# A change to a kernel

A Trainium2 kernel in raw Bass. Each change is traced through the code before it is run; then its result is given, and at the end why.

## The inputs

From the reference program:

~~~python
kernel_name = 'mk_adaln_attn_ffn_d1_seqx_r8_3f3c92'
~~~

The reference program's inputs, by name, type and shape:

~~~text
x: float32 [8, 128, 512]
itok_B_3_7: int32 [8]
itok_B_0_2: int32 [8]
L0_cond_weight: float32 [8, 512, 512]
L0_attn_Wq: float32 [512, 512]
L0_attn_Wk: float32 [512, 128]
L0_attn_Wv: float32 [512, 128]
L0_attn_Wo: float32 [512, 512]
L0_attn_cos: float32 [512, 16]
L0_attn_sin: float32 [512, 16]
L0_cond2_W: float32 [512, 512]
L0_cond2_lora_A: float32 [5, 512, 32]
L0_cond2_lora_B_w: float32 [512, 32]
L0_ffn_W_base: float32 [512, 512]
L0_ffn_b_base: float32 [512]
L0_ffn_W_router: float32 [8, 512]
L0_ffn_A: float32 [8, 16, 512]
L0_ffn_B: float32 [8, 512, 16]
~~~

## The kernel

This version passes the check below. Parts that the changes do not touch are left out, as marked.

~~~python
from contextlib import ExitStack
import concourse.bass as bass
from concourse import mybir
ALU = mybir.AluOpType
ACT = mybir.ActivationFunctionType
AX_X = mybir.AxisListType.X
AX_XY = mybir.AxisListType.XY
F32 = mybir.dt.float32
F32R = mybir.dt.float32r
U32 = mybir.dt.uint32
I32 = mybir.dt.int32
P = 128
MASKED = -3.0e38
def build_program(nc, x, x_t, cond_ids, lora_ids, cond_w_t, w_q, w_kv, w_o, cos, sin, w2, lora_a, lora_b,
                  base_t, base_bias, router_t, experts_a_t, experts_b, out):
    BATCH, T, D = x.shape
    assert T == P
    KT = D // P
    HD = cos.shape[1]
    KV = w_kv.shape[1] // 2
    GROUPS = KV // HD
    PER = D // KV
    HEADS = GROUPS * PER
    PAIRS = GROUPS // 2
    TILE = 2 * HD
    assert KV == P and TILE == 32 and PAIRS == 4 and PER == 4
    EXPERTS = router_t.shape[1]
    RANK = experts_a_t.shape[1] // EXPERTS
    LR = lora_a.shape[2]
    GATES = EXPERTS + EXPERTS * RANK
    NCOND, NLORA = cond_w_t.shape[0], lora_a.shape[0]
    QK = D + KV
    QKV = D + 2 * KV
    FFN = GATES + D
    HALF = FFN // 2
    LEFT = D - HALF
    SCORE_SCALE = float(HD) ** -0.5
    LORA_SCALE = 16 / 32
    MOE_SCALE = 32 / 16
    with ExitStack() as ctx:
        def sb(name, shape, dt=F32):
            return ctx.enter_context(nc.sbuf_tensor(name, shape, dt))
        def sem(name):
            return ctx.enter_context(nc.semaphore(name))
        assert P // LR == 4
        LOW_X, LOW_B, LOW_A = 1, 2, 3
        class Pair:
            def __init__(self, hi, lo):
                self.hi, self.lo = hi, lo
        def pair(name, shape):
            return Pair(sb(name + "_hi", shape, F32R), sb(name + "_lo", shape, F32R))
        bank = [ctx.enter_context(nc.psum_tensor(f"bank{i}", [P, 512], F32)) for i in range(8)]
        s_ps = bank[0:4]
        c_ps, d_ps, x_ps, y_ps = bank[4:8]
        SIDE = slice(D - P, D)
        qkv_w = pair("qkv_w", [P, KT, QKV])
        fused_w = pair("fused_w", [P, KT, FFN])
        lora_g = sb("lora_g", [P, FFN], F32R)
        cond_raw = sb("cond_raw", [P, KT, D])
        cond_w = pair("cond_w", [P, KT, D])
        a_raw = sb("a_raw", [P, KT, LR])
        bias_row = sb("bias_row", [P, D])
        ids = sb("ids", [1, 2 * BATCH], I32)
        shared = sb("shared", [P, 2 * KT * FFN], F32R)
        def part(at, size):
            return shared[:, at:at + KT * size].rearrange("p (k n) -> p k n", k=KT)
        ffn_w = Pair(part(0, FFN), part(KT * FFN, FFN))
        o_w = Pair(part(0, D), part(KT * D, D))
        moe_b = Pair(shared[:, 2 * KT * D:2 * KT * D + D], shared[:, 2 * KT * D + D:2 * KT * D + 2 * D])
        late = sb("late", [P, 2 * KT * D], F32R)
        w2_w = Pair(*(late[:, n * KT * D:(n + 1) * KT * D].rearrange("p (k n) -> p k n", k=KT) for n in range(2)))
        split = lambda n: late[:, n * D:(n + 1) * D].rearrange("p (k n) -> p k n", k=KT)
        ctx_t = Pair(split(0), split(1))
        x1_t = Pair(split(2), split(3))
        lora_aw = late[:, 4 * D:5 * D].rearrange("p (k a r) -> p k a r", k=KT, r=LR)
        hidden_t = Pair(late[:, 5 * D:5 * D + P], late[:, 5 * D + P:5 * D + 2 * P])
        low_t = late[:, 5 * D + 2 * P:5 * D + 3 * P]
        lora_b_raw = sb("lora_b_raw", [P, KT, LR])
        lora_bw = pair("lora_bw", [P, KT, P // LR, LR])
        stage_a = sb("stage_a", [P, KT * QKV])
        stage_b = sb("stage_b", [P, KT * D])
        stage_c = sb("stage_c", [P, D])
        ident = sb("ident", [P, P])
        causal = sb("causal", [P, P])
        later = sb("later", [P, P])
        later_r = sb("later_r", [P, P], F32R)
        ident_r = sb("ident_r", [P, P], F32R)
        own_e = sb("own_e", [P, 2])
        own_p = sb("own_p", [P, PER])
        own_max = sb("own_max", [P, 2])
        pick_max = [sb(f"pick_max{e}", [P, P], F32R) for e in range(2)]
        rope_cos = sb("rope_cos", [P, HD])
        rope_sin = sb("rope_sin", [P, HD])
        expert_no = sb("expert_no", [P, EXPERTS])
        xt_raw = sb("xt_raw", [P, KT, P])
        xt = pair("xt", [P, KT, P])
        turn = sb("turn", [P, D])
        c_t = pair("c_t", [P, KT, P])
        rope_a = sb("rope_a", [P, QK])
        rope_b = sb("rope_b", [P, QK])
        qk = rope_b
        q_t = [pair(f"q_t{i}", [P, PER, P]) for i in range(2)]
        k_pad = [pair(f"k_pad{i}", [P, 2, P]) for i in range(2)]
        v_ones = [[sb(f"v_ones{i}{e}", [P, PAIRS, 2, HD]) for e in range(2)] for i in range(2)]
        waited = sb("waited", [1, PER])
        thrown = sb("thrown", [P, 2, PAIRS, 2, P])
        neg_max = sb("neg_max", [P, PAIRS, 2 * PER])
        max_cols = sb("max_cols", [P, PAIRS, 4, 2 * PER])
        max_rows = sb("max_rows", [P, PER, P], F32R)
        probs_e = [stage_a, sb("probs_1", [P, KT * D])]
        probs_t = [[t[:, j * D:(j + 1) * D] for j in range(PAIRS)] for t in probs_e]
        turned = [sb(f"turned{e}", [P, D // TILE, 2, HD]) for e in range(2)]
        inv_sum = sb("inv_sum", [P, 2, D // TILE])
        scaled = sb("scaled", [P, D // TILE, 2, HD])
        ctx_n = sb("ctx_n", [P, D])
        x_nat = sb("x_nat", [P, D])
        x1 = sb("x1", [P, D])
        x1_bias = sb("x1_bias", [P, D])
        gates = sb("gates", [P, GATES])
        top = sb("top", [P, 8])
        top_at = sb("top_at", [P, 8], U32)
        top_no = sb("top_no", [P, 2])
        neg_top = sb("neg_top", [P, 1])
        top_less = sb("top_less", [P, 2])
        top_exp = sb("top_exp", [P, 2])
        top_sum = sb("top_sum", [P, 1])
        top_inv = sb("top_inv", [P, 1])
        top_w = sb("top_w", [P, 2])
        pick = sb("pick", [P, 2, EXPERTS])
        gate = sb("gate", [P, EXPERTS])
        hidden = sb("hidden", [P, EXPERTS * RANK])
        out_sb = sb("out_sb", [P, D])
        ids_in, tables_in, bias_in = sem("ids_in"), sem("tables_in"), sem("bias_in")
        cond_in, xt_in, x_in, a_in = sem("cond_in"), sem("xt_in"), sem("x_in"), sem("a_in")
        qkv_in = [sem(f"qkv_in{k}") for k in range(KT)]
        cond_first_in = [sem(f"cond_first_in{k}") for k in range(KT)]
        o_in, w2_in, ffn_in, b_in, lb_in = sem("o_in"), sem("w2_in"), sem("ffn_in"), sem("b_in"), sem("lb_in")
        out_free = sem("out_free")
        zeroed, tables_made, owns_made, sin_signed = (sem("zeroed"), sem("tables_made"), sem("owns_made"),
                                                      sem("sin_signed"))
        qkv_hi, o_hi, w2_hi, ffn_hi, b_hi = sem("qkv_hi"), sem("o_hi"), sem("w2_hi"), sem("ffn_hi"), sem("b_hi")
        qkv_lo, o_lo, w2_lo, ffn_lo, b_lo = sem("qkv_lo"), sem("o_lo"), sem("w2_lo"), sem("ffn_lo"), sem("b_lo")
        lb_hi, lb_lo, fused, fused_hi, fused_lo = (sem("lb_hi"), sem("lb_lo"), sem("fused"), sem("fused_hi"),
                                                   sem("fused_lo"))
        cond_hi, cond_lo, cond_lo_first, xt_hi, xt_lo = (sem("cond_hi"), sem("cond_lo"), sem("cond_lo_first"),
                                                         sem("xt_hi"), sem("xt_lo"))
        a_hi, a_lo = sem("a_hi"), sem("a_lo")
        c_done, c_copied, ct_done, ct_hi, ct_lo = (sem("c_done"), sem("c_copied"), sem("ct_done"), sem("ct_hi"),
                                                   sem("ct_lo"))
        q_done, kv_done, rope_q, rope_k, qk_ready, v_ready = (sem("q_done"), sem("kv_done"), sem("rope_q"),
                                                              sem("rope_k"), sem("qk_ready"), sem("v_ready"))
        qkt_done, q_hi, q_lo, k_hi, k_lo = sem("qkt_done"), sem("q_hi"), sem("q_lo"), sem("k_hi"), sem("k_lo")
        scored, maxed, max_split, max_t, max_spread = (sem("scored"), sem("maxed"), sem("max_split"), sem("max_t"),
                                                       sem("max_spread"))
        scored_t, exped, ctx_done = sem("scored_t"), sem("exped"), sem("ctx_done")
        ctx_turned, inverted, ctx_scaled, ctx_normed, ctx_hi, ctx_lo = (
            sem("ctx_turned"), sem("inverted"), sem("ctx_scaled"), sem("ctx_normed"), sem("ctx_hi"), sem("ctx_lo"))
        attn_done, x1_ready, x1b_ready = sem("attn_done"), sem("x1_ready"), sem("x1b_ready")
        x1t_done, x1t_hi, x1t_lo = sem("x1t_done"), sem("x1t_hi"), sem("x1t_lo")
        low_done, low_hi, low_lo = sem("low_done"), sem("low_hi"), sem("low_lo")
        gates_done, gating, top_exped, x_base_added, hidden_ready = (
            sem("gates_done"), sem("gating"), sem("top_exped"), sem("x_base_added"), sem("hidden_ready"))
        ht_done, ht_hi, ht_lo, ffn_done, out_ready = (sem("ht_done"), sem("ht_hi"), sem("ht_lo"), sem("ffn_done"),
                                                      sem("out_ready"))
        FUSED = 2 * (KT + 1)
        fused_cols = (slice(0, HALF), slice(HALF, FFN))
        fused_ps = lambda n: (c_ps, x_ps)[n % 2][:, 0:HALF]
        four_times = lambda t: t[:, :, :].unsqueeze(2).broadcast_to([P, KT, P // LR, LR])
        f32 = lambda ap: ap.bitcast(F32)
        flat = lambda t: t[:, :, :].rearrange("p a b -> p (a b)")
        ROUNDS = range(-1, BATCH + 2)
        batch = lambda b: 0 <= b < BATCH
        tile_rows = lambda j: slice(j * TILE, (j + 1) * TILE)
        block = ctx.enter_context(nc.Block())
        @block.sync
        def _(sp):
            def load_condition(g):
                n = sp.value_load(ids[0:1, g:g + 1], min_val=0, max_val=NCOND - 1)
                if g == 1:
                    sp.wait_ge(cond_lo_first, KT)
                else:
                    sp.wait_ge(cond_lo, KT * (g - 1))
                sp.wait_ge(xt_lo, g)
                sp.dma_start(cond_raw[:, :, :],
                             cond_w_t[bass.ds(n, 1), :, :].rearrange("a (k p) o -> p (a k) o", p=P)
                             ).then_inc(cond_in, 16)
                sp.dma_start(xt_raw[:, :, :], x_t[g:g + 1, :, :].rearrange("a (k p) s -> p (a k) s", p=P)
                             ).then_inc(xt_in, 16)
            def load_batch(b):
                n = sp.value_load(ids[0:1, b + BATCH:b + BATCH + 1], min_val=0, max_val=NLORA - 1)
                if b > 0:
                    sp.wait_ge(a_lo, b)
                sp.dma_start(a_raw[:, :, :], lora_a[bass.ds(n, 1), :, :].rearrange("a (k p) r -> p (a k) r", p=P)
                             ).then_inc(a_in, 16)
                if b > 0:
                    sp.wait_ge(x1_ready, b)
                sp.dma_start(x_nat[:, :], x[b:b + 1, :, :].rearrange("a s d -> s (a d)")).then_inc(x_in, 16)
            def store(q):
                sp.wait_ge(out_ready, q + 1)
                sp.dma_start(out[q:q + 1, :, :].rearrange("a s d -> s (a d)"), out_sb[:, :]).then_inc(out_free, 16)
            def first_loads():
                sp.dma_start(ids[0:1, 0:BATCH], cond_ids.rearrange("(a n) -> a n", a=1)).then_inc(ids_in, 16)
                sp.dma_start(ids[0:1, BATCH:2 * BATCH], lora_ids.rearrange("(a n) -> a n", a=1)).then_inc(ids_in, 16)
                sp.dma_start(xt_raw[:, :, :], x_t[0:1, :, :].rearrange("a (k p) s -> p (a k) s", p=P)
                             ).then_inc(xt_in, 16)
                stage_qkv = stage_a[:, :].rearrange("p (k n) -> p k n", k=KT)
                for k in range(KT):
                    sp.dma_start(stage_qkv[:, k, D:QKV], w_kv[k * P:(k + 1) * P, :]).then_inc(qkv_in[k], 16)
                sp.wait_ge(ids_in, 32)
                n = sp.value_load(ids[0:1, 0:1], min_val=0, max_val=NCOND - 1)
                for k in range(KT):
                    sp.dma_start(cond_raw[:, k:k + 1, :], cond_w_t[bass.ds(n, 1), k * P:(k + 1) * P, :]
                                 .rearrange("a p o -> p a o")).then_inc(cond_first_in[k], 16)
                for k in range(KT):
                    sp.dma_start(stage_qkv[:, k, 0:D], w_q[k * P:(k + 1) * P, :]).then_inc(qkv_in[k], 16)
                sp.dma_start(rope_cos[:, :], cos[0:P, :]).then_inc(tables_in, 16)
                sp.dma_start(rope_sin[:, :], sin[0:P, :]).then_inc(tables_in, 16)
                for k in range(KT):
                    sp.dma_start(stage_b[:, k * D:(k + 1) * D], w2[k * P:(k + 1) * P, :]).then_inc(w2_in, 16)
                sp.dma_start(lora_b_raw[:, :, :], lora_b.rearrange("(k p) r -> p k r", p=P)).then_inc(lb_in, 16)
            def later_weights():
                sp.wait_ge(qkv_lo, KT)
                stage_ffn = stage_a[:, 0:KT * FFN].rearrange("p (k n) -> p k n", k=KT)
                for src, at in ((router_t, 0), (experts_a_t, EXPERTS), (base_t, GATES)):
                    sp.dma_start(stage_ffn[:, :, at:at + src.shape[1]], src.rearrange("(k p) n -> p k n", p=P)
                                 ).then_inc(ffn_in, 16)
                sp.dma_start(bias_row[:, :], base_bias.partition_broadcast(P)).then_inc(bias_in, 16)
                sp.dma_start(stage_c[:, :], experts_b).then_inc(b_in, 16)
                sp.wait_ge(w2_lo, KT)
                sp.dma_start(stage_b[:, :].rearrange("p (k n) -> p k n", k=KT),
                             w_o.rearrange("(k p) n -> p k n", p=P)).then_inc(o_in, 16)
            first_loads()
            for t in ROUNDS:
                f, q, g = t + 1, t - 2, t + 2
                if batch(f) and batch(g):
                    load_condition(g)
                if t == -1:
                    later_weights()
                if batch(q):
                    store(q)
                if batch(t):
                    load_batch(t)
            sp.wait_ge(out_free, 16 * (BATCH + 1))
        @block.gpsimd
        def _(pool):
            def tables():
                pool.memset(ident[:, :], 0.0).then_inc(zeroed, 1)
                pool.memset(causal[:, :], 0.0).then_inc(zeroed, 1)
                pool.memset(later[:, :], 0.0).then_inc(zeroed, 1)
                pool.wait_ge(zeroed, 3)
                pool.affine_select(out=ident[:, :], in_=ident[:, :], compare_op=ALU.not_equal, fill=1.0, base=0,
                                   pattern=[[-1, P]], channel_multiplier=1).then_inc(tables_made, 1)
                pool.affine_select(out=causal[:, :], in_=causal[:, :], compare_op=ALU.is_ge, fill=MASKED,
                                   base=0, pattern=[[-1, P]], channel_multiplier=1).then_inc(tables_made, 1)
                pool.affine_select(out=later[:, :], in_=later[:, :], compare_op=ALU.is_ge, fill=MASKED,
                                   base=0, pattern=[[1, P]], channel_multiplier=-1).then_inc(tables_made, 1)
                for i in range(2):
                    for e in range(2):
                        pool.memset(v_ones[i][e][:, :, 1, :], 1.0).then_inc(zeroed, 1)
                pool.memset(max_cols[:, :, 2:4, :], 0.0).then_inc(zeroed, 1)
                pool.iota(expert_no[:, :], [[1, EXPERTS]], base=0, channel_multiplier=0,
                          allow_small_or_imprecise_dtypes=True).then_inc(zeroed, 1)
                pool.memset(out_sb[:, :], 0.0).then_inc(out_free, 16)
            def split_xt(g):
                pool.wait_ge(xt_hi, g + 1)
                pool.tensor_tensor(xt.lo[:, :, :], xt_raw[:, :, :], f32(xt.hi[:, :, :]), ALU.subtract
                                   ).then_inc(xt_lo, 1)
            def split_condition(g, k):
                pool.wait_ge(cond_hi, KT * g + k + 1)
                pool.tensor_tensor(cond_w.lo[:, k, :], cond_raw[:, k, :], f32(cond_w.hi[:, k, :]), ALU.subtract
                                   ).then_inc(cond_lo, 1)
            def split_output():
                for k in range(KT):
                    pool.wait_ge(o_hi, k + 1)
                    pool.tensor_tensor(o_w.lo[:, k, :], stage_b[:, k * D:(k + 1) * D], f32(o_w.hi[:, k, :]),
                                       ALU.subtract).then_inc(o_lo, 1)
            def split_a(b):
                pool.wait_ge(a_hi, b + 1)
                pool.tensor_tensor(lora_aw[:, :, LOW_A, :], a_raw[:, :, :], f32(lora_aw[:, :, 0, :]), ALU.subtract
                                   ).then_inc(a_lo, 1)
            def add_rotated(f, multiplied, at, w):
                pool.wait_ge(multiplied, f + 1)
                pool.tensor_tensor(qk[:, at:at + w], rope_a[:, at:at + w], rope_b[:, at:at + w], ALU.add
                                   ).then_inc(qk_ready, 1)
            def add_bias(r):
                if r == 0:
                    pool.wait_ge(bias_in, 16)
                pool.wait_ge(x1_ready, r + 1)
                if r > 0:
                    pool.wait_ge(out_ready, r)
                pool.tensor_tensor(x1_bias[:, :], x1[:, :], bias_row[:, :], ALU.add).then_inc(x1b_ready, 1)
            tables()
            split_xt(0)
            for t in ROUNDS:
                f, r, g = t + 1, t - 1, t + 2
                prep = batch(f) and batch(g)
                if t == 1:
                    split_output()
                if prep:
                    split_condition(g, 0)
                    split_condition(g, 1)
                if batch(r):
                    split_a(r)
                if prep:
                    split_condition(g, 2)
                if batch(f):
                    add_rotated(f, rope_k, D, KV)
                    add_rotated(f, rope_q, 0, D)
                if prep:
                    split_condition(g, 3)
                    split_xt(g)
                if batch(r):
                    add_bias(r)
        @block.scalar
        def _(act):
            def copy(out, in_, scale=1.0):
                return nc.scalar.activation(out, in_, ACT.Copy, scale=scale)
            def split_xt(g):
                act.wait_ge(xt_in, 16 * (g + 1))
                copy(flat(xt.hi), flat(xt_raw)).then_inc(xt_hi, 1)
            def split_condition(g, ks):
                for k in ks:
                    if g == 0:
                        act.wait_ge(cond_first_in[k], 16)
                    else:
                        act.wait_ge(cond_in, 16 * g)
                    copy(cond_w.hi[:, k, :], cond_raw[:, k, :]).then_inc(cond_hi, 1)
            def split_qkv():
                for k in range(KT):
                    act.wait_ge(qkv_in[k], 32)
                    copy(qkv_w.hi[:, k, :], stage_a[:, k * QKV:(k + 1) * QKV]).then_inc(qkv_hi, 1)
            def split_second():
                act.wait_ge(w2_in, 16 * KT)
                for k in range(KT):
                    copy(w2_w.hi[:, k, :], stage_b[:, k * D:(k + 1) * D]).then_inc(w2_hi, 1)
                act.wait_ge(lb_in, 16)
                copy(lora_bw.hi[:, :, :, :], four_times(lora_b_raw)).then_inc(lb_hi, 1)
            def split_ffn():
                act.wait_ge(ffn_in, 48)
                for k in range(KT):
                    copy(ffn_w.hi[:, k, :], stage_a[:, k * FFN:(k + 1) * FFN]).then_inc(ffn_hi, 1)
            def split_fused(n):
                act.wait_ge(fused, n + 1)
                to = lora_g[:, fused_cols[n % 2]] if n < 2 else fused_w.hi[:, n // 2 - 1, fused_cols[n % 2]]
                copy(to, fused_ps(n)).then_inc(fused_hi, 1)
            def split_output():
                act.wait_ge(o_in, 16)
                act.wait_ge(fused, FUSED)
                for k in range(KT):
                    copy(o_w.hi[:, k, :], stage_b[:, k * D:(k + 1) * D]).then_inc(o_hi, 1)
                act.wait_ge(b_in, 16)
                copy(moe_b.hi, stage_c[:, :]).then_inc(b_hi, 1)
            def split_a(b):
                act.wait_ge(a_in, 16 * (b + 1))
                copy(lora_aw[:, :, 0:LOW_A, :], a_raw[:, :, :].unsqueeze(2).broadcast_to([P, KT, LOW_A, LR])
                     ).then_inc(a_hi, 1)
            def exp_top(q):
                act.wait_ge(gating, 6 * q + 4)
                nc.scalar.activation(top_exp[:, :], top_less[:, :], ACT.Exp).then_inc(top_exped, 1)
            def copy_c(f):
                act.wait_ge(c_done, f + 1)
                copy(turn[:, :], y_ps[:, :]).then_inc(c_copied, 1)
            def split_hidden(q):
                act.wait_ge(ht_done, q + 1)
                copy(hidden_t.hi, d_ps[:, SIDE]).then_inc(ht_hi, 1)
            def split_c(f):
                act.wait_ge(ct_done, f + 1)
                copy(flat(c_t.hi), y_ps[:, :]).then_inc(ct_hi, 1)
            def split_context(r):
                act.wait_ge(ctx_normed, r + 1)
                copy(flat(ctx_t.hi), ctx_n[:, :]).then_inc(ctx_hi, 1)
            def copy_v(f):
                act.wait_ge(kv_done, f + 1)
                if f == 0:
                    act.wait_ge(zeroed, 9)
                v = d_ps[:, KV:2 * KV].rearrange("s (j e d) -> s j e d", e=2, d=HD)
                for e in range(2):
                    copy(v_ones[f % 2][e][:, :, 0, :], v[:, :, e, :]).then_inc(v_ready, 1)
            def split_qk(f):
                act.wait_ge(qkt_done, f + 1)
                if f == 0:
                    act.wait_ge(owns_made, 3)
                for e in range(2):
                    copy(k_pad[f % 2].hi[:, e, :], d_ps[:, SIDE], own_e[:, e:e + 1]).then_inc(k_hi, 1)
                copy(flat(q_t[f % 2].hi), y_ps[:, :], SCORE_SCALE).then_inc(q_hi, 1)
            def exp_scores(t, e):
                if t == 0 and e == 0:
                    act.wait_ge(ffn_lo, KT)
                if t > 0:
                    act.wait_ge(ctx_done, 2 * t - 1 + e)
                for j in range(PAIRS):
                    act.wait_ge(scored_t, 8 * t + PAIRS * e + j + 1)
                    nc.scalar.activation(probs_t[e][j], s_ps[j][:, :], ACT.Exp).then_inc(exped, 1)
            def split_x1(r):
                act.wait_ge(x1t_done, r + 1)
                copy(flat(x1_t.hi), x_ps[:, :]).then_inc(x1t_hi, 1)
            def split_low(r):
                act.wait_ge(low_done, r + 1)
                copy(low_t, y_ps[:, 0:P], LORA_SCALE).then_inc(low_hi, 1)
# ... lines 400 to 412 left out
                    split_fused(0)
                if batch(f):
                    split_c(f)
                if t == -1:
                    split_second()
                if prep:
                    split_condition(g, range(KT))
                    split_xt(g)
                if t == 0:
                    split_fused(1)
                    split_fused(2)
                    split_fused(3)
                if batch(f):
                    copy_v(f)
                if batch(r):
                    split_context(r)
                if t == -1:
                    split_ffn()
                if t == 0:
                    split_fused(4)
                if batch(t):
                    exp_scores(t, 0)
                if t == 0:
                    split_fused(5)
                if batch(f):
                    split_qk(f)
                if batch(r):
                    split_x1(r)
                if t == 0:
                    split_fused(6)
                    split_fused(7)
                if batch(t):
                    exp_scores(t, 1)
                if t == 0:
                    split_fused(8)
                    split_fused(9)
                    split_output()
                if batch(r):
                    split_low(r)
                if batch(t):
                    split_a(t)
        @block.vector
        def _(dve):
            def low_of(lo, value, hi):
                return nc.vector.tensor_tensor(lo, value, f32(hi), ALU.subtract)
            def owns():
                dve.wait_ge(tables_made, 1)
                nc.vector.tensor_reduce(own_e[:, :], ident[:, :].rearrange("r (j e d) -> r e j d", e=2, d=HD), AX_XY,
                                        ALU.add).then_inc(owns_made, 1)
                nc.vector.tensor_reduce(own_p[:, :], ident[:, :].rearrange("r (a p e) -> r p a e", p=PER, e=2), AX_XY,
                                        ALU.add).then_inc(owns_made, 1)
                nc.vector.tensor_reduce(own_max[:, :],
                                        ident[:, :].rearrange("r (j i e) -> r e j i", i=TILE // 2, e=2)
                                        [:, :, :, 0:2 * PER], AX_XY, ALU.add).then_inc(owns_made, 1)
                dve.wait_ge(owns_made, 3)
                for e in range(2):
                    nc.vector.tensor_copy(pick_max[e][:, :], own_max[:, e:e + 1].broadcast_to([P, P])
                                          ).then_inc(owns_made, 1)
                dve.wait_ge(tables_made, 3)
                nc.vector.tensor_copy(ident_r[:, :], ident[:, :]).then_inc(owns_made, 1)
                nc.vector.tensor_copy(later_r[:, :], later[:, :]).then_inc(owns_made, 1)
            def split_first():
                for k in range(KT):
                    dve.wait_ge(cond_hi, k + 1)
                    low_of(cond_w.lo[:, k, :], cond_raw[:, k, :], cond_w.hi[:, k, :]).then_inc(cond_lo_first, 1)
                for k in range(KT):
                    dve.wait_ge(qkv_hi, k + 1)
                    low_of(qkv_w.lo[:, k, :], stage_a[:, k * QKV:(k + 1) * QKV], qkv_w.hi[:, k, :]
                           ).then_inc(qkv_lo, 1)
                dve.wait_ge(tables_in, 32)
                nc.vector.tensor_scalar(rope_sin[:, 0:HD // 2], rope_sin[:, 0:HD // 2], -1.0, None, ALU.mult
                                        ).then_inc(sin_signed, 1)
            def split_second():
                for k in range(KT):
                    dve.wait_ge(w2_hi, k + 1)
                    low_of(w2_w.lo[:, k, :], stage_b[:, k * D:(k + 1) * D], w2_w.hi[:, k, :]).then_inc(w2_lo, 1)
                dve.wait_ge(lb_hi, 1)
                low_of(lora_bw.lo[:, :, :, :], four_times(lora_b_raw), lora_bw.hi[:, :, :, :]).then_inc(lb_lo, 1)
            def split_ffn():
                for k in range(KT):
                    dve.wait_ge(ffn_hi, k + 1)
                    low_of(ffn_w.lo[:, k, :], stage_a[:, k * FFN:(k + 1) * FFN], ffn_w.hi[:, k, :]
                           ).then_inc(ffn_lo, 1)
            def split_fused(n):
                dve.wait_ge(fused_hi, n + 1)
                cols = fused_cols[n % 2]
                if n < 2:
                    rows = slice(LOW_B * LR, (LOW_B + 1) * LR)
                    low_of(lora_g[rows, cols], fused_ps(n)[rows, :], lora_g[rows, cols]).then_inc(fused_lo, 1)
                else:
                    low_of(fused_w.lo[:, n // 2 - 1, cols], fused_ps(n), fused_w.hi[:, n // 2 - 1, cols]
                           ).then_inc(fused_lo, 1)
            def split_experts():
                dve.wait_ge(b_hi, 1)
                low_of(moe_b.lo, stage_c[:, :], moe_b.hi).then_inc(b_lo, 1)
            def maxima(t, p):
                dve.wait_ge(scored, PER * t + (2 if p < 2 else PER))
                if t > 0 or p > 1:
                    dve.wait_ge(maxed, HEADS * t + 2 * PAIRS * (p - 1))
                nc.vector.memset(waited[0:1, p:p + 1], 0.0)
                for j in range(PAIRS):
                    for e in range(2):
                        at = (p % 2) * 2 * P + e * P
                        nc.vector.tensor_tensor_reduce(thrown[:, p % 2, j, e, :], s_ps[j][:, at:at + P], causal[:, :], -1.0,
                                                       -MASKED, ALU.add, ALU.min,
                                                       neg_max[:, j, 2 * p + e:2 * p + e + 1]).then_inc(maxed, 1)
            def split_maxima(t):
                if t > 0:
                    dve.wait_ge(max_t, t)
                dve.wait_ge(maxed, HEADS * (t + 1))
                nc.vector.tensor_copy(max_cols[:, :, 0, :].bitcast(F32R), neg_max[:, :, :]).then_inc(max_split, 1)
                dve.wait_ge(max_split, 2 * t + 1)
                nc.vector.tensor_tensor(max_cols[:, :, 1, :], neg_max[:, :, :], max_cols[:, :, 0, :], ALU.subtract
                                        ).then_inc(max_split, 1)
            def spread_maxima(t):
                if t == 0:
                    dve.wait_ge(owns_made, 7)
                if t > 0:
                    dve.wait_ge(scored_t, 8 * t)
                dve.wait_ge(max_t, t + 1)
                nc.vector.tensor_tensor(max_rows[:, :, :], x_ps[:, SIDE].unsqueeze(1).broadcast_to([P, PER, P]),
                                        own_p[:, :].unsqueeze(2).broadcast_to([P, PER, P]), ALU.mult
                                        ).then_inc(max_spread, 1)
            def turn_context(r, e):
                dve.wait_ge(ctx_done, 2 * r + e + 1)
                if r > 0:
                    dve.wait_ge(ctx_scaled, 2 * r - 1 + e)
                nc.vector.transpose(turned[e][:, :, :, :].rearrange("q b s d -> q (b s d)"), (c_ps, d_ps)[e][:, :]
                                    ).then_inc(ctx_turned, 1)
            def scale_context(r, e):
                dve.wait_ge(ctx_turned, 2 * r + e + 1)
                nc.vector.reciprocal(inv_sum[:, e, :], turned[e][:, :, 1, 0]).then_inc(inverted, 1)
                dve.wait_ge(inverted, 2 * r + e + 1)
                if r > 0:
                    dve.wait_ge(ctx_normed, r)
                nc.vector.tensor_tensor(scaled[:, :, e, :], turned[e][:, :, 0, :],
                                        inv_sum[:, e, :].unsqueeze(2).broadcast_to([P, D // TILE, HD]), ALU.mult
                                        ).then_inc(ctx_scaled, 1)
            def turn_back(r):
                dve.wait_ge(ctx_scaled, 2 * (r + 1))
                if r > 0:
                    dve.wait_ge(ctx_lo, r)
                nc.vector.transpose(ctx_n[:, :], scaled[:, :, :, :].rearrange("q b e d -> q (b e d)")
                                    ).then_inc(ctx_normed, 1)
            def split_context(r):
                dve.wait_ge(ctx_hi, r + 1)
                low_of(flat(ctx_t.lo), ctx_n[:, :], flat(ctx_t.hi)).then_inc(ctx_lo, 1)
            def split_c(f):
                dve.wait_ge(ct_hi, f + 1)
                low_of(flat(c_t.lo), y_ps[:, :], flat(c_t.hi)).then_inc(ct_lo, 1)
            def rotate(f, src, at, n):
                half = HD // 2
                head = lambda tile, at: tile[:, at:at + n * HD].rearrange("s (h d) -> s h d", d=HD)
                tab = lambda tile, lo, w: tile[:, lo:lo + w].unsqueeze(1).broadcast_to([P, n, w])
                nc.vector.tensor_tensor(head(rope_a, at), head(src, 0), tab(rope_cos, 0, HD), ALU.mult)
                for to, frm in ((0, half), (half, 0)):
                    last = nc.vector.tensor_tensor(head(rope_b, at)[:, :, to:to + half],
                                                   head(src, 0)[:, :, frm:frm + half],
                                                   tab(rope_sin, to, half), ALU.mult)
                return last
            def rotate_q(f):
                dve.wait_ge(q_done, f + 1)
                if f == 0:
                    dve.wait_ge(sin_signed, 1)
                else:
                    dve.wait_ge(qkt_done, f)
                rotate(f, y_ps, 0, D // HD).then_inc(rope_q, 1)
            def rotate_k(f):
                dve.wait_ge(v_ready, 2 * (f + 1))
                if f == 0:
                    dve.wait_ge(sin_signed, 1)
                else:
                    dve.wait_ge(qkt_done, f)
                rotate(f, d_ps, D, GROUPS).then_inc(rope_k, 1)
            def split_qk(f):
                dve.wait_ge(k_hi, 2 * (f + 1))
                for e in range(2):
                    nc.vector.scalar_tensor_tensor(k_pad[f % 2].lo[:, e, :], d_ps[:, SIDE], own_e[:, e:e + 1],
                                                   f32(k_pad[f % 2].hi[:, e, :]), ALU.mult, ALU.subtract
                                                   ).then_inc(k_lo, 1)
                dve.wait_ge(q_hi, f + 1)
                nc.vector.scalar_tensor_tensor(flat(q_t[f % 2].lo), y_ps[:, :], SCORE_SCALE,
                                               f32(flat(q_t[f % 2].hi)), ALU.mult, ALU.subtract).then_inc(q_lo, 1)
            def add_x(r):
                dve.wait_ge(attn_done, r + 1)
                dve.wait_ge(x_in, 16 * (r + 1))
                if r > 0:
                    dve.wait_ge(x1b_ready, r)
                nc.vector.tensor_tensor(x1[:, :], x_ps[:, :], x_nat[:, :], ALU.add).then_inc(x1_ready, 1)
            def split_x1(r):
                dve.wait_ge(x1t_hi, r + 1)
                low_of(flat(x1_t.lo), x_ps[:, :], flat(x1_t.hi)).then_inc(x1t_lo, 1)
            def split_low(r):
                dve.wait_ge(low_hi, r + 1)
                rows = slice(LOW_X * LR, (LOW_X + 1) * LR)
                nc.vector.scalar_tensor_tensor(low_t[rows, :], y_ps[rows, 0:P], LORA_SCALE, f32(low_t[rows, :]),
                                               ALU.mult, ALU.subtract).then_inc(low_lo, 1)
            def choose_experts(q):
# ... lines 611 to 613 left out
                dve.wait_ge(gating, n + 1)
                nc.vector.tensor_reduce(neg_top[:, :], gates[:, 0:EXPERTS], AX_X, ALU.max, negate=True
                                        ).then_inc(gating, 1)
                nc.vector.max(top[:, :], gates[:, 0:EXPERTS]).then_inc(gating, 1)
# ... lines 618 to 623 left out
            def add_x_base(q):
                dve.wait_ge(x1b_ready, q + 1)
                nc.vector.tensor_tensor(x1_bias[:, 0:LEFT], c_ps[:, GATES:HALF], x1_bias[:, 0:LEFT], ALU.add
                                        ).then_inc(x_base_added, 1)
            def gate_hidden(q):
# ... lines 629 to 645 left out
                nc.vector.tensor_tensor(hidden[:, :].rearrange("s (e n) -> s e n", n=RANK),
                                        gates[:, EXPERTS:GATES].rearrange("s (e n) -> s e n", n=RANK),
                                        gate[:, :].unsqueeze(2).broadcast_to([P, EXPERTS, RANK]), ALU.mult
                                        ).then_inc(hidden_ready, 1)
            def split_hidden(q):
                dve.wait_ge(ht_hi, q + 1)
                low_of(hidden_t.lo, d_ps[:, SIDE], hidden_t.hi).then_inc(ht_lo, 1)
            def add_out(q):
                dve.wait_ge(ffn_done, q + 1)
                dve.wait_ge(x_base_added, q + 1)
                dve.wait_ge(out_free, 16 * (q + 1))
                nc.vector.tensor_tensor(out_sb[:, LEFT:], x_ps[:, 0:HALF], x1_bias[:, LEFT:], ALU.add)
                nc.vector.tensor_tensor(out_sb[:, 0:LEFT], x_ps[:, HALF:D], x1_bias[:, 0:LEFT], ALU.add
                                        ).then_inc(out_ready, 1)
            owns()
            split_first()
            for t in ROUNDS:
# ... lines 663 to 666 left out
                if batch(t):
                    if t == 0:
                        dve.wait_ge(tables_made, 2)
                    maxima(t, 0)
                if batch(q):
# ... lines 672 to 718 left out
                if t == -1:
                    split_ffn()
                if batch(r):
                    split_x1(r)
                if t == 0:
                    split_fused(6)
                    split_fused(7)
                    split_fused(8)
                    split_fused(9)
                    split_experts()
                if batch(r):
                    split_low(r)
        @block.tensor
        def _(pe):
            def with_high(out, lhs, rhs, cols):
                for k in range(KT):
                    nc.tensor.matmul(out, lhs.hi[:, k, :], rhs.hi[:, k, cols], start=(k == 0), stop=False)
                    nc.tensor.matmul(out, lhs.hi[:, k, :], rhs.lo[:, k, cols], start=False, stop=False)
            def with_low(out, lhs, rhs, cols, last=True):
                for k in range(KT):
                    mm = nc.tensor.matmul(out, lhs.lo[:, k, :], rhs.hi[:, k, cols], start=False,
                                          stop=(last and k == KT - 1))
                return mm
            def transposes(out, tile):
                for k in range(KT):
                    mm = nc.tensor.transpose(out[:, k * P:(k + 1) * P], tile[:, k * P:(k + 1) * P], ident[:, :])
                return mm
            passes = lambda a, b: ((a.hi, b.hi), (a.hi, b.lo), (a.lo, b.hi))
            def score(t, p):
                if p == 0:
                    pe.wait_ge(k_lo, 2 * (t + 1))
                    pe.wait_ge(q_lo, t + 1)
                    if t > 0:
                        pe.wait_ge(exped, 8 * t)
                elif p == 2:
                    pe.wait_ge(maxed, HEADS * t + HEADS // 2)
                at = (p % 2) * 2 * P
                for n, (query, key) in enumerate(passes(q_t[t % 2], k_pad[t % 2])):
                    for j in range(PAIRS):
                        mm = nc.tensor.matmul(s_ps[j][:, at:at + 2 * P], query[tile_rows(j), p, :],
                                              key[tile_rows(j), :, :], start=(n == 0), stop=(n == 2))
                mm.then_inc(scored, 1)
            def transpose_maxima(t):
                pe.wait_ge(max_split, 2 * (t + 1))
                if t == 0:
                    pe.wait_ge(fused_lo, 4)
                if t > 1:
                    pe.wait_ge(out_ready, t - 1)
                nc.tensor.transpose(x_ps[:, SIDE], max_cols[:, :, :, :].rearrange("t j i h -> t (j i h)"), ident[:, :]
                                    ).then_inc(max_t, 1)
            def score_t(t, e):
                if e == 0:
                    pe.wait_ge(maxed, HEADS * (t + 1))
                    if t == 0:
                        pe.wait_ge(owns_made, 7)
                for j in range(PAIRS):
                    if e == 1:
                        pe.wait_ge(exped, 8 * t + j + 1)
                    nc.tensor.matmul(s_ps[j][:, :], ident_r[:, :], later_r[:, :].unsqueeze(1).broadcast_to([P, PER, P]),
                                     start=True, stop=False)
                for key, query in passes(k_pad[t % 2], q_t[t % 2]):
                    for j in range(PAIRS):
                        nc.tensor.matmul(s_ps[j][:, :], key[tile_rows(j), e, :], query[tile_rows(j), :, :],
                                         start=False, stop=False)
                if e == 0:
                    pe.wait_ge(max_spread, t + 1)
                for j in range(PAIRS):
                    nc.tensor.matmul(s_ps[j][:, :], pick_max[e][tile_rows(j), :], max_rows[tile_rows(j), :, :],
                                     start=False, stop=True).then_inc(scored_t, 1)
            def context(r, e):
                if e == 0:
                    pe.wait_ge(v_ready, 2 * (r + 1))
                    if r > 0:
                        pe.wait_ge(x_base_added, r)
                elif r > 0:
                    pe.wait_ge(ht_lo, r)
                for j in range(PAIRS):
                    pe.wait_ge(exped, 8 * r + PAIRS * e + j + 1)
                    mm = nc.tensor.matmul((c_ps, d_ps)[e][tile_rows(j), :], v_ones[r % 2][e][:, j, :, :], probs_t[e][j],
                                          start=True, stop=True)
                mm.then_inc(ctx_done, 1)
            def condition(f):
                pe.wait_ge(xt_hi, f + 1)
                pe.wait_ge(xt_lo, f + 1)
                for k in range(KT):
                    if f == 0:
                        pe.wait_ge(cond_lo_first, k + 1)
                    else:
                        pe.wait_ge(cond_lo, KT * (f - 1) + k + 1)
                    nc.tensor.matmul(y_ps[:, :], xt.hi[:, k, :], cond_w.hi[:, k, :], start=(k == 0), stop=False)
                    nc.tensor.matmul(y_ps[:, :], xt.hi[:, k, :], cond_w.lo[:, k, :], start=False, stop=False)
                    mm = nc.tensor.matmul(y_ps[:, :], xt.lo[:, k, :], cond_w.hi[:, k, :], start=False,
                                          stop=(k == KT - 1))
                mm.then_inc(c_done, 1)
            def transpose_c(f):
                pe.wait_ge(c_copied, f + 1)
                if f == 0:
                    pe.wait_ge(tables_made, 1)
                transposes(y_ps, turn).then_inc(ct_done, 1)
            def project_q(f):
                pe.wait_ge(ct_lo, f + 1)
                if f == 0:
                    pe.wait_ge(qkv_lo, KT)
                with_high(y_ps[:, :], c_t, qkv_w, slice(0, D))
                with_low(y_ps[:, :], c_t, qkv_w, slice(0, D)).then_inc(q_done, 1)
            def project_kv(f):
                if f > 1:
                    pe.wait_ge(ctx_turned, 2 * (f - 1))
                with_high(d_ps[:, 0:2 * KV], c_t, qkv_w, slice(D, QKV))
                with_low(d_ps[:, 0:2 * KV], c_t, qkv_w, slice(D, QKV)).then_inc(kv_done, 1)
            def transpose_qk(f):
                pe.wait_ge(qk_ready, 2 * (f + 1))
                nc.tensor.transpose(d_ps[:, SIDE], qk[:, D:QK], ident[:, :])
                transposes(y_ps, qk).then_inc(qkt_done, 1)
            def project_out(r):
                pe.wait_ge(o_lo, KT)
                pe.wait_ge(ctx_hi, r + 1)
                if batch(r + 1):
                    pe.wait_ge(max_spread, r + 2)
                elif r > 0:
                    pe.wait_ge(out_ready, r)
                with_high(x_ps[:, :], ctx_t, o_w, slice(0, D))
                pe.wait_ge(ctx_lo, r + 1)
                with_low(x_ps[:, :], ctx_t, o_w, slice(0, D)).then_inc(attn_done, 1)
            def transpose_x1(r):
                pe.wait_ge(x1_ready, r + 1)
                transposes(x_ps, x1).then_inc(x1t_done, 1)
            def project_low(r):
# ... lines 847 to 852 left out
                for k in range(KT):
                    for rows in (x1_t.hi, x1_t.lo):
                        mm = nc.tensor.matmul(y_ps[:, 0:P], lora_aw[:, k, :, :].rearrange("p a r -> p (a r)"),
                                              rows[:, k, :], start=(k == 0 and rows is x1_t.hi),
                                              stop=(k == KT - 1 and rows is x1_t.lo))
                mm.then_inc(low_done, 1)
            def project_ffn(r, n, to):
                if r == 0:
                    pe.wait_ge(fused_lo, FUSED)
                with_high(to[:, 0:HALF], x1_t, fused_w, fused_cols[n])
                with_low(to[:, 0:HALF], x1_t, fused_w, fused_cols[n], last=False)
                pe.wait_ge(low_lo, r + 1)
                return nc.tensor.matmul(to[:, 0:HALF], low_t, lora_g[:, fused_cols[n]], start=False, stop=(n == 0))
            def transpose_hidden(q):
                pe.wait_ge(hidden_ready, 6 * (q + 1))
                nc.tensor.transpose(d_ps[:, SIDE], hidden[:, :], ident[:, :]).then_inc(ht_done, 1)
            def finish_ffn(q):
                pe.wait_ge(b_lo, 1)
                pe.wait_ge(ht_hi, q + 1)
                for to, cols, first in ((x_ps[:, 0:HALF], slice(LEFT, D), False),
                                        (x_ps[:, HALF:D], slice(0, LEFT), True)):
                    nc.tensor.matmul(to, hidden_t.hi, moe_b.hi[:, cols], start=first, stop=False)
                    nc.tensor.matmul(to, hidden_t.hi, moe_b.lo[:, cols], start=False, stop=False)
                    if not first:
                        pe.wait_ge(ht_lo, q + 1)
                    mm = nc.tensor.matmul(to, hidden_t.lo, moe_b.hi[:, cols], start=False, stop=True)
                mm.then_inc(ffn_done, 1)
            def fuse(n):
# ... lines 881 to 889 left out
                for k in range(KT):
# ... lines 891 to 894 left out
                    else:
                        rows = slice((n // 2 - 1) * P, n // 2 * P)
                        hi, lo = w2_w.hi[:, k, rows], w2_w.lo[:, k, rows]
                    nc.tensor.matmul(fused_ps(n), hi, ffn_w.hi[:, k, cols], start=(k == 0), stop=False)
                    nc.tensor.matmul(fused_ps(n), hi, ffn_w.lo[:, k, cols], start=False, stop=False)
                    mm = nc.tensor.matmul(fused_ps(n), lo, ffn_w.hi[:, k, cols], start=False, stop=(k == KT - 1))
                mm.then_inc(fused, 1)
            for t in ROUNDS:
# ... lines 903 to 964 left out
def kernel(x, itok_B_3_7, itok_B_0_2, L0_cond_weight, L0_attn_Wq, L0_attn_Wk, L0_attn_Wv, L0_attn_Wo, L0_attn_cos,
# ... lines 966 to 972 left out
    D = a["x"].shape[2]
    HD = a["L0_attn_cos"].shape[1]
    KV = a["L0_attn_Wk"].shape[1]
    GROUPS, PER = KV // HD, D // KV
    experts, _, rank = a["L0_ffn_B"].shape
    arrays = {
# ... lines 979 to 982 left out
        "cond_w_t": lay(a["L0_cond_weight"].transpose(0, 2, 1)),
        "w_q": lay(a["L0_attn_Wq"].reshape(D, GROUPS, PER, HD).transpose(0, 2, 1, 3).reshape(D, D)),
        "w_kv": lay(np.concatenate([a["L0_attn_Wk"], a["L0_attn_Wv"]], axis=1)),
        "w_o": lay(a["L0_attn_Wo"].reshape(GROUPS, PER, HD, D).transpose(1, 0, 2, 3).reshape(D, D)),
        "cos": lay(a["L0_attn_cos"]),
        "sin": lay(a["L0_attn_sin"]),
# ... lines 989 to 996 left out
    }
    nc = bacc.Bacc("TRN2", target_bir_lowering=False, num_devices=1)
    aps = {n: nc.dram_tensor(n, v.shape, mybir.dt.from_np(v.dtype), kind="ExternalInput").ap()
           for n, v in arrays.items()}
    out = nc.dram_tensor("out", a["x"].shape, F32, kind="ExternalOutput").ap()
# ... lines 1002 to 1005 left out
~~~

## The check

Each version is built for the chip and then run in the instruction-level simulator with its race detector on. The run must end, and the outputs must be finite and agree with the reference within bounds. A version can fail by a data race, a semaphore race, a deadlock, NaN or inf, wrong values, a read of memory that it has not written, or a refusal by the build. The simulator fills memory that was never written with NaN and refuses most reads of bytes that still belong to an earlier tile. The race detector takes semaphore waits and drains, with what follows from them, as order. Queue order serves between TensorE's matmuls and transposes, except in the row-tile case below; on another engine it does not order a compute instruction's write after an earlier compute instruction's read, whatever the distance. It also counts as data races, when nothing orders them, two engines on one PSUM bank and 32-partition quadrant, reads included; two matmuls from different row tiles of one tiling mode into one bank and quadrant; and two Pool instructions in which different Q7 cores both read or both write the same 16 partitions, the cores being counted from each operand's start partition. A wait on an engine's compute instruction covers its earlier compute instructions. Most reads of SBUF or PSUM bytes last written under another tensor's name are refused, padding included.

## Change 1, to the kernel above

~~~diff
--- before.py
+++ after.py
@@ -9,6 +9,7 @@
 F32R = mybir.dt.float32r
 U32 = mybir.dt.uint32
 I32 = mybir.dt.int32
+BF16 = mybir.dt.bfloat16
 P = 128
 MASKED = -3.0e38
 def build_program(nc, x, x_t, cond_ids, lora_ids, cond_w_t, w_q, w_kv, w_o, cos, sin, w2, lora_a, lora_b,
@@ -82,9 +83,8 @@
         stage_c = sb("stage_c", [P, D])
         ident = sb("ident", [P, P])
         causal = sb("causal", [P, P])
-        later = sb("later", [P, P])
-        later_r = sb("later_r", [P, P], F32R)
-        ident_r = sb("ident_r", [P, P], F32R)
+        later_b = sb("later_b", [P, PAIRS, P], BF16)
+        ident_b = sb("ident_b", [P, P], BF16)
         own_e = sb("own_e", [P, 2])
         own_p = sb("own_p", [P, PER])
         own_max = sb("own_max", [P, 2])
@@ -104,6 +104,7 @@
         v_ones = [[sb(f"v_ones{i}{e}", [P, PAIRS, 2, HD]) for e in range(2)] for i in range(2)]
         waited = sb("waited", [1, PER])
         thrown = sb("thrown", [P, 2, PAIRS, 2, P])
+        later = thrown[:, 0, :, 0, :]
         neg_max = sb("neg_max", [P, PAIRS, 2 * PER])
         max_cols = sb("max_cols", [P, PAIRS, 4, 2 * PER])
         max_rows = sb("max_rows", [P, PER, P], F32R)
@@ -246,14 +247,18 @@
             def tables():
                 pool.memset(ident[:, :], 0.0).then_inc(zeroed, 1)
                 pool.memset(causal[:, :], 0.0).then_inc(zeroed, 1)
-                pool.memset(later[:, :], 0.0).then_inc(zeroed, 1)
+                pool.memset(later[:, :, :], 0.0).then_inc(zeroed, 1)
                 pool.wait_ge(zeroed, 3)
                 pool.affine_select(out=ident[:, :], in_=ident[:, :], compare_op=ALU.not_equal, fill=1.0, base=0,
                                    pattern=[[-1, P]], channel_multiplier=1).then_inc(tables_made, 1)
                 pool.affine_select(out=causal[:, :], in_=causal[:, :], compare_op=ALU.is_ge, fill=MASKED,
                                    base=0, pattern=[[-1, P]], channel_multiplier=1).then_inc(tables_made, 1)
-                pool.affine_select(out=later[:, :], in_=later[:, :], compare_op=ALU.is_ge, fill=MASKED,
-                                   base=0, pattern=[[1, P]], channel_multiplier=-1).then_inc(tables_made, 1)
+                for j in range(PAIRS):
+                    pool.wait_ge(tables_made, 2 + j)
+                    pool.affine_select(out=later[tile_rows(j), :, :], in_=later[tile_rows(j), :, :],
+                                       compare_op=ALU.is_ge, fill=MASKED, base=0, pattern=[[-TILE, PAIRS], [1, P]],
+                                       channel_multiplier=-1).then_inc(tables_made, 1)
+                pool.wait_ge(tables_made, 2 + PAIRS)
                 for i in range(2):
                     for e in range(2):
                         pool.memset(v_ones[i][e][:, :, 1, :], 1.0).then_inc(zeroed, 1)
@@ -468,9 +473,9 @@
                 for e in range(2):
                     nc.vector.tensor_copy(pick_max[e][:, :], own_max[:, e:e + 1].broadcast_to([P, P])
                                           ).then_inc(owns_made, 1)
-                dve.wait_ge(tables_made, 3)
-                nc.vector.tensor_copy(ident_r[:, :], ident[:, :]).then_inc(owns_made, 1)
-                nc.vector.tensor_copy(later_r[:, :], later[:, :]).then_inc(owns_made, 1)
+                dve.wait_ge(tables_made, 2 + PAIRS)
+                nc.vector.tensor_copy(ident_b[:, :], ident[:, :]).then_inc(owns_made, 1)
+                nc.vector.tensor_copy(later_b[:, :, :], later[:, :, :]).then_inc(owns_made, 1)
             def split_first():
                 for k in range(KT):
                     dve.wait_ge(cond_hi, k + 1)
@@ -774,8 +779,10 @@
                 for j in range(PAIRS):
                     if e == 1:
                         pe.wait_ge(exped, 8 * t + j + 1)
-                    nc.tensor.matmul(s_ps[j][:, :], ident_r[:, :], later_r[:, :].unsqueeze(1).broadcast_to([P, PER, P]),
-                                     start=True, stop=False)
+                    for b in range(PAIRS):
+                        nc.tensor.matmul(s_ps[j][tile_rows(b), :], ident_b[tile_rows(j), tile_rows(j)],
+                                         later_b[tile_rows(j), b, :].unsqueeze(1).broadcast_to([TILE, PER, P]),
+                                         start=True, stop=False)
                 for key, query in passes(k_pad[t % 2], q_t[t % 2]):
                     for j in range(PAIRS):
                         nc.tensor.matmul(s_ps[j][:, :], key[tile_rows(j), e, :], query[tile_rows(j), :, :],
~~~

### Trace

1. The diff, hunk by hunk.
   - `BF16` is defined.
   - `later`, `later_r` and `ident_r` (three [128,128] 4-byte tensors) go. `later_b` [128,4,128] and `ident_b` [128,128], both bf16, come in.
   - `later` becomes the view `thrown[:, 0, :, 0, :]`, [128,4,128] fp32.
   - Pool `tables()`: the memset covers the view. One `affine_select` becomes four, on 32 partitions each, with waits `tables_made` 2+j and then 6.
   - DVE `owns()`: the wait rises from 3 to 6, and the copies fill `ident_b` and `later_b`.
   - PE `score_t`: one K=128 mask matmul per bank becomes four of K=32, M=32, N=512.

2. Space and names. Per partition, 3×512 = 1536 bytes leave and 1024+256 = 1280 arrive, so SBUF use falls. `later` is created after `thrown`, and `tile_rows` and `PAIRS` exist before the blocks. No remaining printed line uses `ident_r` or `later_r`. Parts of `fuse`, `project_low`, `choose_experts`, `gate_hidden` and `kernel` are left out and are not guessed at.

3. Do the mask values come out the same? Formerly row r, column s held MASKED where s − r < 0. Now `pattern=[[-TILE, PAIRS], [1, P]]`, `channel_multiplier=-1`, `base=0` gives s − 32b − m, with m the channel within the 32-row operand. Row 32j+m, block b, column s is therefore masked where s < 32b+m. For j=0, b=0 this covers rows 0..31; for j=2, b=1, rows 32..63; for j=3, b=3, rows 96..127. Each row tile j thus holds a folded copy of the whole mask. This rests on the channel being counted from the operand's first partition, which the repeated `base=0` in the loop presumes; the Trainium skill does not say. The free shape [4,128] matches the two pattern pairs.

4. What does the matmul deliver? `ident_b[tile_rows(j), tile_rows(j)]` is a 32×32 identity, because the diagonal block of the identity is itself one. The output at `s_ps[j][tile_rows(b), :]` is row m = `later_b[32j+m, b, s]`, repeated for the four heads: 4×128 = 512 columns, one bank. That is the mask for key row 32b+m. MASKED = −3.0e38 lies below bf16's largest magnitude, about 3.39e38, and rounds to a finite value nearby. The zeros of the identity add signed zeros only. Masked scores still give exp = 0, and unmasked entries receive exactly 0.

5. Operand legality. Stationary and moving operands both start at partition 32j and both are bf16; the output starts at 32b. The tensor-engine page of the Trainium skill allows tile positions at 0/32/64/96 that match the operand starts. N is 512 and the output is fp32 PSUM. The bf16 instructions and the float32r ones share only the fp32 accumulator.

6. Do the `start=True` flags destroy each other? By the PSUM page of the Trainium skill, a first matmul clears its bank across the quadrants it writes. With b=0..3 in bank j, each clears and writes quadrant b alone, all 512 columns. After four trips, all 128 rows are written with their bits set. The key/query passes and the `pick_max` matmul then add with `start=False`. No quadrant is missed and none is cleared twice in a group.

7. Could two row tiles meet in one bank? Bank `s_ps[j]` receives mask matmuls from row tile j, `key[tile_rows(j), ...]` from row tile j, `pick_max[e][tile_rows(j), :]` from row tile j, and `score`'s `query[tile_rows(j), p, :]` from row tile j. The neighbours j=0, b=3 and j=1, b=0 use banks 0 and 1. Every pair in one bank shares its row tile, so queue order serves.

8. Other engines on the bank. For e=0, `pe.wait_ge(maxed, HEADS * (t + 1))` puts the DVE reads first. For e=1, `pe.wait_ge(exped, 8 * t + j + 1)` precedes all four b matmuls of bank j, so ACT has finished reading it: t=0, j=0 needs 1; t=1, j=3 needs 12. The b loop sits inside that wait, which answers the question.

9. Pool cores. A 32-partition operand at 32j is served by cores counted from its start, so j=1 puts core 0 on partitions 32..47, where core 2 worked for the memset and for `ident` and `causal`. Is each such pair ordered? `pool.wait_ge(zeroed, 3)` covers the memsets. `pool.wait_ge(tables_made, 2 + j)` needs 2 before j=0, so `ident` and `causal` are complete; it needs 3, 4, 5 before j=1, 2, 3. The final wait for 6 precedes the `v_ones` memsets, which use all cores again. All are separated by completion waits.

10. Semaphore counts. `tables_made` reaches 2+4 = 6. DVE waits for 1, 2 and 6, and PE for 1. The value 2 can be met only by `ident` and `causal`, as the third increment is issued after a wait for 2. The value 6 needs all. `zeroed` still reaches 3+4+1+1 = 9 for `copy_v`. `owns_made` is 3+2+2 = 7, as the waits in `score_t` and `spread_maxima` require. Pool waits only on its own earlier work here, so no cycle forms.

11. Reads of the new tensors. `ident_b` and `later_b` are filled whole by DVE after `dve.wait_ge(tables_made, 2 + PAIRS)`. PE reads them from t=0 after `pe.wait_ge(owns_made, 7)`. The view is filled by the Pool memset under the name `thrown` and read under that same name, so neither NaN nor a foreign name is met.

12. The reused bytes: `maxima(0, 0)` writes `thrown[:, 0, j, 0, :]`, which the DVE copy into `later_b` read. DVE queue order does not order a write after a read, and `maxima` has no wait on `owns_made` 7. Does anything else order them? `maxima(0, 0)` waits `scored` ≥ 2. PE's `score(0, 0)` begins with `pe.wait_ge(k_lo, 2 * (t + 1))`, and `k_lo` is incremented by DVE's `split_qk(0)`, which follows `owns()` in the DVE queue. A wait on that instruction covers the earlier copy. The chain copy → `k_lo` → `scored` → `maxima` orders the overwrite. Pool's writes precede the copy through the wait for 6, so they too lie before it. After that, no printed line reads `later`; later rounds write `thrown` under the `maxed` waits as formerly.

13. Weighing. The riskiest new access is the overwrite of the aliased mask in `thrown`, closed by `pe.wait_ge(k_lo, 2 * (t + 1))` together with the `scored` wait. The Pool core overlaps are closed by the wait in each trip, and the PSUM quadrants by the one row tile per bank. What remains is the channel origin of `affine_select` on a partition slice, a small risk of wrong values. The forecast is a pass.

Verdict before the run: it passes the check (chance of passing: 88 in 100).

### Result

The version passed the check. It also gave the right result on a Trainium2 chip.

## Why change 1 passed

A near version failed with a data race:

~~~text
RaceCondition: Serialization hazard (Pool instruction with Q7 core 2 reading SBUF partitions 32-47 then Pool instruction with Q7 core 0 reading SBUF partitions 32-47): the earlier instruction is Pool instruction #10 and engine Pool is only synchronized with Pool instructions through #7 when the current instruction issues; two Q7 cores both reading, or both writing, the same 16 SBUF partitions at the same time can corrupt data and hang the Pool engine (seen on trn2 hardware). Make the Pool engine wait for the earlier instruction's completion before it issues the current one.
Earlier instruction:
[cut]
~~~

From that version to this one:

~~~diff
--- before.py
+++ after.py
@@ -255,7 +255,9 @@
                                    base=0, pattern=[[-1, P]], channel_multiplier=1).then_inc(tables_made, 1)
                 for j in range(PAIRS):
+                    pool.wait_ge(tables_made, 2 + j)
                     pool.affine_select(out=later[tile_rows(j), :, :], in_=later[tile_rows(j), :, :],
                                        compare_op=ALU.is_ge, fill=MASKED, base=0, pattern=[[-TILE, PAIRS], [1, P]],
                                        channel_multiplier=-1).then_inc(tables_made, 1)
+                pool.wait_ge(tables_made, 2 + PAIRS)
                 for i in range(2):
                     for e in range(2):
~~~

The riskiest new lines are the four in-place `affine_select` calls on `later[tile_rows(j), :, :]`. A Pool operand starting at partition 32 puts Q7 core 0 on partitions 32-47, where core 2 works for an operand starting at 0.

`ident` and `causal` are read by full-height `affine_select` calls just before, and Pool's queue does not hold one core back for another. `pool.wait_ge(tables_made, 2 + j)` does: it asks for 2 before j=0, so both full-height calls are complete, and for 3, 4 and 5 before the later trips. The final wait for 6 stands before the full-height `v_ones` memsets.

The near version lacks both waits. Its message names core 2 reading partitions 32-47, then core 0 reading them, with Pool synchronized only through #7. The later instruction is likely the j=1 call and #10 likely the `causal` call; the message as shown does not name them. The rule, that two cores must not both read or both write the same 16 partitions unordered, comes from the message and the stated check.

The reuse of `thrown` also holds. The copy into `later_b` precedes DVE's `k_lo` increments, which `score(0, 0)` awaits; `maxima(0, 0)` awaits `scored` at 2. Mask matmuls into bank j all come from row tile j.

The trace in hindsight. The forecast was right. Step 9 decided it: it set core 0 on partitions 32..47 against core 2's earlier work and closed the pair with the loop's wait, which is the line the near version lacks. Step 12 closed the overwrite of `thrown`.

Step 3 left open whether `affine_select` counts its channel from the operand's first partition; the correct values, in the simulator and on the chip, settle that for these operands. Step 8 names only the DVE readers for e=0; the earlier ACT reads are closed by `pe.wait_ge(exped, 8 * t)` in `score`. The order of the round calls is partly left out; step 12 needs that `owns()` is called first, which is printed, and that `score(0, 0)` is among the first two `score` calls on PE, which is left out.

To carry over. When a full-height Pool instruction is split into partition slices, count the Q7 cores from each operand's start and look for a completion wait between every two instructions in which different cores read, or write, the same 16 partitions.
